# A change to a kernel

A Trainium2 kernel in raw Bass. Each change is traced through the code before it is run; then its result is given, and at the end why.

## The inputs

From the reference program:

~~~python
kernel_name = 'mk_seq_postln_d2_jaxref_r4_8a5948'
~~~

The reference program's inputs, by name, type and shape:

~~~text
L0_attn_x: float32 [4, 1024, 256]
L0_attn_Wq: float32 [256, 256]
L0_attn_Wk: float32 [256, 256]
L0_attn_Wv: float32 [256, 512]
L0_attn_Wg: float32 [256, 512]
L0_attn_Wgk1: float32 [256, 16]
L0_attn_Wgk2: float32 [16, 256]
L0_attn_bgk2: float32 [256]
L0_attn_Wo: float32 [512, 256]
L0_attn_rms_w: float32 [128]
L0_ffn_ln_gamma: float32 [256]
L0_ffn_ln_beta: float32 [256]
L0_ffn_router_w: float32 [8, 256]
L0_ffn_gate_up_w: float32 [8, 1536, 256]
L0_ffn_down_w: float32 [8, 256, 768]
L0_ffn_shared_gate_up_w: float32 [512, 256]
L0_ffn_shared_down_w: float32 [256, 256]
L1_attn_Wq: float32 [512, 256]
L1_attn_bq: float32 [512]
L1_attn_Wk: float32 [512, 256]
L1_attn_bk: float32 [512]
L1_attn_Wv: float32 [256, 256]
L1_attn_bv: float32 [256]
L1_attn_Wo: float32 [256, 256]
L1_attn_bo: float32 [256]
L1_attn_head_norm_w: float32 [16, 16]
L1_attn_lq1: float32 [16, 16]
L1_attn_lk1: float32 [16, 16]
L1_attn_lq2: float32 [16, 16]
L1_attn_lk2: float32 [16, 16]
L1_ffn_Wr: float32 [256, 8]
L1_ffn_Wi: float32 [8, 256, 256]
L1_ffn_Wo: float32 [8, 256, 256]
~~~

## The kernel

This version passes the check below. Parts that the changes do not touch are left out, as marked.

~~~python
from collections import namedtuple
from contextlib import ExitStack
import numpy as np
import concourse.bass as bass
from concourse import mybir
F32 = mybir.dt.float32
BF16 = mybir.dt.bfloat16
F32R = mybir.dt.float32r
I32 = mybir.dt.int32
U32 = mybir.dt.uint32
NT = 71
ALU = mybir.AluOpType
# ... lines 13 to 16 left out
class Step:
    def __init__(self, sem):
        self.sem, self.n = sem, 0
    def on(self, ins):
        ins.then_inc(self.sem, 1)
        self.n += 1
        return self.n
# ... lines 24 to 40 left out
def layernorm_stats(e, step, ST, MV, tiles):
# ... lines 42 to 44 left out
    for i in range(len(tiles)):
        e.wait_ge(step.sem, first + i)
        a = e.bn_aggr(MV[:, i, :], ST[:, i, :])
    return a
def rsqrt(e, step, K, dst, src, tmp, scale, col):
    n = step.on(e.activation(tmp, src, ACT.Ln, bias=K.EPS[:, col:col + 1], scale=scale))
    e.wait_ge(step.sem, n)
    return e.activation(dst, tmp, ACT.Exp, scale=-0.5)
# ... lines 53 to 58 left out
def gla(nc, A, K, PS, D, own):
    ctx = ExitStack()
    S = GLA(K.banks[0])
# ... lines 62 to 86 left out
    ST8 = sb("S", [128, 2, 2, 4, 128])
# ... lines 88 to 129 left out
    def pool(e):
        for d, z in ((XG, 1.0), (QG, 0.0), (KZ, 0.0), (AT, 0.0), (ST8, 0.0), (NALL, 0.0)):
            e.memset(d[:], z).then_inc(S.g_cleared, 1)
        for t in range(9):
            u = t - 1
            if t < 8:
                for h in HALF:
# ... lines 137 to 141 left out
                    e.tensor_tensor(KG[:, h, :].rearrange("p (c s) -> p c s", s=64), KD[:, h, :].rearrange("p (c s) -> p c s", s=64),
                                    lastc, ALU.mult).then_inc(S.kg, 1)
                for b in QUAD:
# ... lines 145 to 147 left out
                    e.tensor_tensor(SG[:, b, :], SG[:, b, :], RMS[:], ALU.mult).then_inc(S.sg, 1)
            if t > 0:
# ... lines 150 to 153 left out
                e.wait_ge(own.pool.sem, n)
                e.tensor_tensor(nav[:, :, u, :], nav[:, :, u, :], BET[:].unsqueeze(1).to_broadcast([128, 4, 256]), ALU.add).then_inc(S.nr, 1)
    def act(e):
        def explog():
            e.preload_act_table_set("natural_log_exp_and_others")
        for t in range(9):
            u = t - 1
            bank = turned[t]
            if t == 0:
                e.wait_ge(S.g_xt0, 16)
                e.activation(XTH[:], XTS[0][:], ACT.Copy).then_inc(S.xhi, 1)
                e.wait_ge(S.g_ld_w, 64)
                for n in "qkvg":
                    e.activation(WH[n][0][:], raw[n], ACT.Copy).then_inc(S.whi, 1)
            if t < 8:
# ... lines 169 to 173 left out
                e.activation(XG[0:16, :], PS[0:16, bank[0], :], ACT.Copy).then_inc(S.xg, 1)
                explog()
                for p in HALF:
                    kb, c = bank[5 + p], slice(512 * p, 512 * p + 512)
# ... lines 178 to 183 left out
                    e.wait_ge(own.act.sem, n)
                    n = own.act.on(e.activation(GE[:, c], GA[:, c], ACT.Exp, scale=-1.0))
                    e.wait_ge(own.act.sem, n)
                    e.activation(GA[:, c], GE[:, c], ACT.Ln, bias=K.EPS[:, 2:3]).then_inc(S.ga, 1)
                for b in QUAD:
# ... lines 189 to 191 left out
                    e.activation(V[:, b, :], PS[:, bank[(7, 0, 5, 6)[b]], :], ACT.Copy).then_inc(S.vv, 1)
            if t > 0:
                for b in QUAD:
# ... lines 195 to 199 left out
                    e.activation(YT[:, 4 * b:4 * b + 4, :], PS[:, bank[(7, 0, 5, 6)[b]], :].rearrange("p (h s) -> p h s", h=4), ACT.Copy).then_inc(S.yt, 1)
            if t < 8:
                for h in HALF:
                    kb = bank[(7, 0)[h]]
# ... lines 204 to 207 left out
                    e.activation(EP[:, h, :], PS[:, kb, :], ACT.Exp).then_inc(S.ep, 1)
                    if t > 0:
                        e.wait_ge(S.kd, 2 * t)
                    e.activation(EM[:, h, :], PS[:, kb, :], ACT.Exp, scale=-1.0).then_inc(S.em, 1)
# ... lines 212 to 225 left out
            if t < 8:
# ... lines 227 to 232 left out
                if t < 7:
                    e.wait_ge(xt_ld[(t + 1) % 2], nth(t + 1))
                    e.wait_ge(S.pe_g, 4 * t + 4)
                    e.activation(XTH[:], XTS[(t + 1) % 2][:], ACT.Copy).then_inc(S.xhi, 1)
# ... lines 237 to 239 left out
            if t < 8:
                for b in QUAD:
                    for hd in QUAD:
# ... lines 243 to 245 left out
                        if b + hd:
                            e.wait_ge(own.act.sem, n)
                        n = own.act.on(e.activation(SQ[:], PS[:, bank[(3, 4, 7, 0)[b]], 128 * hd:128 * hd + 128], ACT.Square, accum_out=SS[:, 4 * b + hd:4 * b + hd + 1]))
                e.wait_ge(own.act.sem, n)
                rsqrt(e, own.act, K, SR[:], SS[:], SL[:], 1.0 / 128, 0).then_inc(S.sr, 1)
    def dve(e):
        ln_free = [0]
        for t in range(9):
# ... lines 254 to 262 left out
            if t < 8:
# ... lines 264 to 270 left out
                for h in HALF:
# ... lines 272 to 287 left out
                    e.tensor_tensor(KD[:, h, :], PS[:, bank[3 + h], :], EM[:, h, :], ALU.mult).then_inc(S.kd, 1)
# ... lines 289 to 296 left out
            if t < 8:
                for h in HALF:
                    for p in HALF:
# ... lines 300 to 310 left out
                        a.then_inc(S.at, 1)
            if t > 0:
# ... lines 313 to 315 left out
                e.wait_ge(own.dve.sem, n)
# ... lines 317 to 331 left out
            if t < 8:
                for c in HALF:
                    if c == 1 and t > 0:
                        turn_out()
                    for h in HALF:
                        for b in QUAD:
# ... lines 338 to 344 left out
                            e.scalar_tensor_tensor(out=ST8[:, 1 - c, h, b, :], in0=ST8[:, c, h, b, :], scalar=ecol,
                                                   in1=PS[:, bank[5 + h], 128 * b:128 * b + 128], op0=ALU.mult, op1=ALU.add).then_inc(S.ss, 1)
# ... lines 347 to 361 left out
    def pe(e):
# ... lines 363 to 365 left out
        for t in range(9):
# ... lines 367 to 442 left out
            if t < 8:
# ... lines 444 to 460 left out
                for b in QUAD:
# ... lines 462 to 468 left out
                    else:
                        e.wait_ge(S.at, 4 * t + b - 1)
# ... lines 471 to 473 left out
                for b in QUAD:
                    e.wait_ge(S.at, 4 * t + 4)
# ... lines 476 to 492 left out
            if t < 8:
                for c in HALF:
                    if c == 1 and t > 0:
                        turn_out()
                    for h in HALF:
# ... lines 498 to 502 left out
                        for b in QUAD:
                            for hh in HALF:
                                hd = 2 * h + hh
# ... lines 506 to 508 left out
                    for b in QUAD:
                        for h in HALF:
# ... lines 511 to 514 left out
                            for hh in HALF:
                                hd = 2 * h + hh
# ... lines 517 to 536 left out
class Vector:
    def __init__(self, e, step):
        self.e, self.step, self.n = e, step, 0
    def wait(self):
        if self.n:
            self.e.wait_ge(self.step.sem, self.n)
    def put(self, ins):
        self.n = self.step.on(ins)
# ... lines 545 to 551 left out
UP8 = lambda m: m.unsqueeze(2).to_broadcast([128, 32, 8])
# ... lines 553 to 555 left out
def choose_after(v, K, C):
    b3 = [128, 32, 8]
    def top(m, oh, r):
        v.red(m[:], C.PB[:], ALU.max)
        v.tt(C.T8[:], C.PB[:], UP8(m[:]), ALU.is_equal)
        v.tt(C.T8[:], C.T8[:], K.IREV[:].unsqueeze(1).to_broadcast(b3), ALU.mult)
# ... lines 562 to 565 left out
    v.put(v.e.reciprocal(C.R1[:], C.M2[:]))
    v.tt(C.PB[:], C.PB[:], UP8(C.R1[:]), ALU.mult)
    top(C.M1, C.OH, C.R1)
    v.wait()
    v.put(v.e.scalar_tensor_tensor(out=C.PB[:], in0=C.OH[:], scalar=-2.0, in1=C.PB[:], op0=ALU.mult, op1=ALU.add))
    top(C.M2, C.LG, C.R1)
def choice(sb, tag):
    t = [sb(n + tag, [128, 32, 8]) for n in ("LG", "PB", "OH", "T8")] + [sb(n + tag, [128, 32]) for n in ("M1", "M2", "R1")]
    return namedtuple("Choice", "LG PB OH T8 M1 M2 R1")(*t)
# ... lines 575 to 577 left out
def moe(nc, A, K, PS, D, own, before):
    ctx = ExitStack()
    S = MOE(K.banks[1])
    sb = lambda n, s, d=F32: ctx.enter_context(nc.sbuf_tensor(n, s, d))
# ... lines 582 to 584 left out
    WALL = sb("WALL", [128, 8 * 4608])
# ... lines 586 to 602 left out
    at = lambda c, n, k: WALL[:, 7 * 4608 + c:7 * 4608 + c + n].rearrange("p (k n) -> p k n", k=k)
    SGU, SNT, SDN, SHS, XR0 = at(0, 1024, 2), at(1024, 1024, 2), at(2048, 512, 2), at(2560, 1024, 2), at(3584, 1024, 4)
# ... lines 605 to 610 left out
    ctx.close()
    def sp(e):
# ... lines 613 to 617 left out
        def expert(x, c0=0, c1=4608):
            e.dma_start(WALL[:, 4608 * x + c0:4608 * x + c1], A["we"][x][:, c0:c1]).then_inc(S.m_ld_we, 16)
# ... lines 620 to 657 left out
    def pool(e):
# ... lines 659 to 664 left out
        clear(e, K, K.banks[0], 1)
    def act(e):
        leave(e, K, before)
        def turned(t):
            for k in HALF:
# ... lines 670 to 672 left out
                e.activation(SNT[:, k, :], PS[:, k, :], ACT.Copy).then_inc(S.snt, 1)
# ... lines 674 to 691 left out
        for s in range(NT + 1):
            if s > 0:
# ... lines 694 to 697 left out
                e.activation(HB[:, 768:1536], PS[:, b0:b0 + 2, :].rearrange("p k s -> p (k s)")[:, 0:768], ACT.Copy).then_inc(S.ht, 1)
# ... lines 699 to 704 left out
    def dve(e):
        leave(e, K, before)
        v = Vector(e, own.dve)
        def hidden(t):
            for f in HALF:
# ... lines 710 to 713 left out
                e.tensor_tensor(SHS[:, f, :], PS[:, 3 + 2 * f, :], SU, ALU.mult).then_inc(S.shs, 1)
        def added(t):
            for p in HALF:
                kb = (7, 0)[p] if t == 0 else 6 + p
                e.wait_ge(S.pe_sdn, 2 * t + p + 1)
                e.wait_ge(xr_ld[t % 2], nth(t))
                e.tensor_tensor(XR[t % 2][:, 2 * p:2 * p + 2, :], XR[t % 2][:, 2 * p:2 * p + 2, :],
                                PS[:, kb, :].rearrange("p (b d) -> p b d", b=2), ALU.add).then_inc(S.sxa, 1)
# ... lines 722 to 728 left out
        e.tensor_tensor(CC, C.OH[:], C.LG[:], ALU.add).then_inc(S.chosen, 1)
# ... lines 730 to 736 left out
        for x in range(8):
            n = own.dve.on(e.tensor_tensor_scan(INC[:, :, x], ONE[:, 0:32], TOT[:, :, x], 0.0, ALU.mult, ALU.add))
# ... lines 739 to 741 left out
        v.put(e.tensor_tensor(C32, INC[:, 31, :].unsqueeze(2).to_broadcast([128, 8, 32]), CNT[:, 0:32].unsqueeze(1).to_broadcast([128, 8, 32]), ALU.is_gt))
        v.red(TL[:], C32, ALU.add)
        v.wait()
        v.put(e.tensor_tensor_scan(IT[:], ONE[:, 0:8], TL[:], 0.0, ALU.mult, ALU.add))
# ... lines 746 to 750 left out
        v.put(e.scalar_tensor_tensor(out=POS, in0=BT[:].unsqueeze(1).to_broadcast([128, 32, 8]), scalar=128.0, in1=POS, op0=ALU.mult, op1=ALU.add))
        for k, oh in enumerate((C.OH, C.LG)):
            v.tt(C.T8[:], oh[:], POS, ALU.mult)
# ... lines 754 to 757 left out
        v.tt(CT, IT[:].unsqueeze(1).to_broadcast([128, 72, 8]), CNT[:, 32:104].unsqueeze(2).to_broadcast([128, 72, 8]), ALU.is_le)
        v.red(TE[:], CT, ALU.add)
        v.wait()
        v.put(e.tensor_scalar(TE[:], TE[:], 7.0, 4608.0, ALU.min, ALU.mult))
# ... lines 762 to 766 left out
        v.put(e.reciprocal(GT[0][:], GT[1][:]))
        v.tt(GT[1][:], C.R1[:], GT[0][:], ALU.mult)
# ... lines 769 to 779 left out
        for s in range(NT + 1):
            if s < NT:
# ... lines 782 to 787 left out
                e.tensor_tensor(HI, gu[:, 768:1536], SI[:], ALU.mult).then_inc(S.hh, 1)
# ... lines 789 to 795 left out
    def pe(e):
# ... lines 797 to 799 left out
        def turn(t):
            for k in HALF:
                if t > 0:
                    e.wait_ge(S.snt, 2 * t - 1 + k)
                if t == 2 and k == 0:
                    e.wait_ge(S.sxa, 2)
                for b in QUAD:
                    a = e.transpose(PS[:, k, 128 * b:128 * b + 128], nav[:, b, t, 128 * k:128 * k + 128], idn[:])
                a.then_inc(S.pe_snt, 1)
# ... lines 809 to 820 left out
        def down(t):
            e.wait_ge(S.shs, 2 * t + 2)
            for p in HALF:
                kb = (7, 0)[p] if t == 0 else 6 + p
                if t == 0 and p == 1:
                    e.wait_ge(S.snt, 3)
                elif t == 1:
# ... lines 828 to 831 left out
                elif t > 1:
                    e.wait_ge(S.sxa, 2 * t - 1 + p)
                for j in HALF:
                    b = 2 * p + j
                    for f in HALF:
                        a = e.matmul(PS[:, kb, 256 * j:256 * j + 256], SHS[:, f, 128 * b:128 * b + 128], SDN[:, f, :], start=f == 0, stop=f == 1)
                a.then_inc(S.pe_sdn, 1)
        turn(0)
        up(0)
        turn(1)
# ... lines 842 to 848 left out
        for t in range(1, 8):
            if t < 7:
                turn(t + 1)
# ... lines 852 to 854 left out
        def turn_rows(s):
# ... lines 856 to 858 left out
            elif s == 0:
# ... lines 860 to 908 left out
def feed(n):
    if n < 6:
        g, i = 0, n
    else:
        g, i = (n - 6) // 7 + 1, (n - 6) % 7
        if g == 8:
            return "turn", 7, 0
        if i == 2:
            return "turn", g - 1, 0
        i -= i > 2
    return ("sum", g, i) if i < 4 else (("root", "norm")[i - 4], g, 0)
def rope(nc, A, K, PS, D, own, before):
    ctx = ExitStack()
    S = ROPE(K.banks[0])
    sb = lambda n, s, d=F32: ctx.enter_context(nc.sbuf_tensor(n, s, d))
# ... lines 924 to 949 left out
    ctx.close()
    def sp(e):
# ... lines 952 to 973 left out
        for i in range(32):
# ... lines 975 to 978 left out
            if i % 4 == 3:
                b, q = i // 8, i // 4 % 2
                e.wait_ge(S.r_val, i // 2 + 1)
                e.dma_start(D.VP[b][:, 4 * q:4 * q + 4, :], VS[q][:]).then_inc(vs_st[q], 16)
        store(31)
    def pool(e):
# ... lines 985 to 995 left out
        clear(e, K, K.banks[1], 2)
# ... lines 997 to 1007 left out
    def act(e):
        leave(e, K, before)
        def bring(n):
            what, g, _ = feed(n)
# ... lines 1012 to 1014 left out
            if what == "turn":
                c = slice(512 * g, 512 * g + 512)
                for k in HALF:
                    e.wait_ge(S.pe_rx, 2 * g + k + 1)
                    e.activation(XH[:, k, c], PS[:, 6 + k, :], ACT.Copy).then_inc(S.r_xhi, 1)
        def high(i):
# ... lines 1021 to 1023 left out
            e.activation(PP[i % NP][:, 0, :, :], TT[i % NP][:, 0:2, :], ACT.Copy).then_inc(S.r_hi, 1)
# ... lines 1025 to 1028 left out
        for i in HALF:
            e.activation(SQW[i], WW[i], ACT.Square).then_inc(S.r_sqw, 1)
            n = own.act.on(e.activation(BQK[i], BQK[i], ACT.Abs))
        e.wait_ge(own.act.sem, n)
        e.sem_inc(S.r_ab, 1)
        for i in HALF:
            e.activation(WWH[i][:], WW[i], ACT.Copy).then_inc(S.r_wwhi, 1)
        e.wait_ge(S.r_mxw, 4)
        n = own.act.on(e.activation(RW[:], MW[:], ACT.Ln, scale=256.0))
        e.wait_ge(own.act.sem, n)
        e.activation(RW[:], RW[:], ACT.Exp, scale=0.5).then_inc(S.r_rtw, 1)
# ... lines 1040 to 1043 left out
        e.activation(CS[1][:], CS[0][:], ACT.Copy, scale=CQ[:, 1:2]).then_inc(S.r_cs, 1)
        e.wait_ge(S.r_cs, 1)
        e.activation(CS[0][:], CS[0][:], ACT.Copy, scale=CQ[:, 0:1]).then_inc(S.r_cs, 1)
        e.activation(WVH[:], WV1[:], ACT.Copy).then_inc(S.r_vhi, 1)
# ... lines 1048 to 1053 left out
    def dve(e):
        leave(e, K, before)
        def bring(n):
            what, g, i = feed(n)
            xs = [X[:, 4 * g + j, :] for j in range(4)]
            if what == "sum":
                t = 4 * g + i
                for k in HALF:
# ... lines 1062 to 1070 left out
                    e.scalar_tensor_tensor(out=X[:, t, :], in0=YG[z][:], scalar=GT[k][:, t:t + 1],
                                           in1=(XL[g % 2][:, i, :], X[:, t, :])[k], op0=ALU.mult, op1=ALU.add).then_inc(S.r_cmb, 1)
# ... lines 1073 to 1078 left out
            if what == "turn":
# ... lines 1080 to 1101 left out
        n = own.dve.on(e.scalar_tensor_tensor(out=BD[:], in0=RW[:], scalar=1e-15, in1=MB[:], op0=ALU.add, op1=ALU.add))
        e.wait_ge(own.dve.sem, n)
        n = own.dve.on(e.reciprocal(CQ[:], BD[:]))
        e.scalar_tensor_tensor(out=K.SCL[:], in0=BD[:, 0:1], scalar=0.25 * 2.0 / LARGEST / LARGEST, in1=BD[:, 1:2], op0=ALU.mult, op1=ALU.mult)
        e.wait_ge(own.dve.sem, n)
        e.tensor_scalar(CQ[:], CQ[:], LARGEST / 2.0 ** 0.5, None, ALU.mult).then_inc(S.r_cq, 1)
# ... lines 1108 to 1115 left out
        for i in range(32):
            b, qi, c, hf = place(i)
            ka = 2 * (i % 3)
            for h in HALF:
                for o, f in ((0, h), (1, 1 - h)):
# ... lines 1121 to 1124 left out
                    a = e.scalar_tensor_tensor(out=TT[i % NP][:, 2 * o + h, :], in0=PS[:, ka + o, :], scalar=BB[:, qi, 2 * c + o:2 * c + o + 1],
                                               in1=CS[qi][:, f, 512 * hf:512 * hf + 512], op0=ALU.add, op1=ALU.mult)
# ... lines 1127 to 1131 left out
            if i % 4 == 3:
                j = i // 4
                for h in HALF:
# ... lines 1135 to 1139 left out
                    e.tensor_tensor(
                        VS[hf][:, 2 * h:2 * h + 2, 0:272].rearrange("p i (h d) -> p i h d", d=17)[:, :, :, 0:16],
                        PS[:, 6 + h, :].rearrange("p (i h d) -> p i h d", i=2, d=16),
                        BV[:].rearrange("p (h d) -> p h d", d=16).unsqueeze(1).to_broadcast([128, 2, 16, 16]), ALU.add).then_inc(S.r_val, 1)
        low(31)
    def pe(e):
        leave(e, K, before)
        idn = K.IDN
        def bring(n):
            what, g, _ = feed(n)
            if what == "turn":
                for k in HALF:
# ... lines 1152 to 1154 left out
                    elif g > 1:
# ... lines 1156 to 1167 left out
        for i in range(32):
# ... lines 1169 to 1184 left out
            if i % 4 == 3:
                j = i // 4
                for h in HALF:
# ... lines 1188 to 1190 left out
                    elif j == 5:
# ... lines 1192 to 1199 left out
                    a.then_inc(S.pe_val, 1)
    def done(e):
        e.wait_ge(K.cleared, 2)
        e.wait_ge(S.r_lo, 32)
        e.wait_ge(S.r_val, 16)
        for z in range(NP):
            e.wait_ge(pp_st[z], 16 * ((32 - z + NP - 1) // NP))
        for s in vs_st:
# ... lines 1208 to 1214 stand in the diff
def attention(nc, A, K, PS, D, own, before, keep):
    ctx = ExitStack()
    S = ATT(K.banks[1])
    s4 = lambda n, s, d=F32: keep.enter_context(nc.sbuf_tensor(n, s, d))
    sb = lambda n, s, d=F32: ctx.enter_context(nc.sbuf_tensor(n, s, d))
    X = K.X
    NE = 4
    IDB, MR = s4("IDB", [128, 128], BF16), s4("MR", [128, 128], BF16)
    WO1 = s4("WO1", [128, 2, 256])
    BO, HN = s4("BO", [128, 256]), s4("HN", [128, 2])
    L1, L2, NL = s4("L1", [128, 16]), s4("L2", [128, 16]), s4("NL", [128, 16])
    NM = [s4(f"NM{i}", [128, 2, 2, 2, 8]) for i in range(2)]
    MP = [s4(f"MP{i}", [32, 2, 128], F16) for i in range(2)]
# ... lines 1228 to 1234 stand in the diff
    KS = [sb(f"KS{i}", [128, 2, 1024], F16) for i in range(4)]
    VP = [sb(f"VP{i}", [128, 8, 288]) for i in range(2)]
    E = sb("E", [128, NE, 4, 512])
    LQ = OB[:].rearrange("p i d -> p (i d)").rearrange("p (a d) -> p a d", d=256)
    OTT = OB[:].rearrange("p i d -> p (i d)").rearrange("p (k s) -> p k s", k=2)
    li = 0.8 - 0.6 * 1.0
    ctx.close()
    qk_ld = (S.a_qk0, S.a_qk1, S.a_qk2, S.a_qk3)
    row_ld = (S.a_row0, S.a_row1, S.a_row2, S.a_row3)
    vp_ld = (S.a_vp0, S.a_vp1)
# ... lines 1245 to 1249 left out
    unit_of = dict(zip(slots, range(19)))
    NU = len(units)
    blocks = [(p, kt) for p in HALF for kt in range(4 * p + 4)]
    def tail(w):
        return (w - 9) // 8 if w >= 9 and w % 8 == 1 else None
    turns = {}
    order = []
    def turn(key, sem, value):
        n = len(order)
        turns[key] = (2 * (n % 2), order[n - 2] if n > 1 else None)
        order.append((sem, value))
    for w in range(-2, 32):
        for s in range(24):
            if w + 2 < 32 and s in unit_of:
                turn(("max", w + 2, s), S.mx, NU * (w + 2) + unit_of[s] + 1)
# ... lines 1265 to 1271 stand in the diff
                    for k in HALF:
                        turn(("join", b, k), S.pj, 2 * b + k + 1)
                if s in (8, 13):
                    q = s // 13
# ... lines 1276 to 1282 stand in the diff
        turn(("out", 3, q), S.op, 7 + q)
    pairs_free = order[-2:]
    pv = lambda k: PS[:, k:k + 2, :]
    flat2 = lambda k: pv(k).rearrange("p k s -> p (k s)")
    singles = (4, 5, 6)
    def span(m):
        p, kt = blocks[m % 12]
        q0 = max(128 * kt, 512 * p)
        return p, kt, q0, 512 * p + 512 - q0
    def sp(e):
        before.done(e)
        e.dma_start(E[:, 0, 0, 0:128], A["c_mrc"]).then_inc(S.a_ld_m, 16)
# ... lines 1295 to 1298 left out
        def fetch(v):
            b, g = v // 8, v % 8
            if v > 3:
                e.wait_ge(S.pe_av, 12 * (v - 3))
# ... lines 1303 to 1308 left out
        def put_rows(v):
            e.wait_ge(S.mlow, v + 1)
# ... lines 1311 to 1314 left out
        def values(b):
            if b > 1:
                e.wait_ge(S.pe_av, 96 * (b - 1))
            e.dma_start(VP[b % 2][:], D.VP[b]).then_inc(vp_ld[b % 2], 16)
# ... lines 1319 to 1330 left out
    def pool(e):
        before.done(e)
        for i in (1, 3):
            for x in HALF:
                e.memset(KS[i][64 * x + 32:64 * x + 64], MAXUNIT).then_inc(S.ones_k, 1)
        e.wait_ge(S.ones_k, 8)
        e.wait_ge(S.a_ld_w, 48)
        for b in QUAD:
# ... lines 1339 to 1344 stand in the diff
            e.tensor_tensor(OA[b % 2][:, :, 32 * g:32 * g + 32].rearrange("p i (h d) -> p i h d", d=16), O1[:], O2[:], ALU.add).then_inc(S.oa, 1)
        def square(b, i):
            e.wait_ge(S.oa, 8 * b + 8)
            if b > 0:
                e.wait_ge(S.pe_op, 2 * b)
            else:
                e.wait_ge(S.lam2, 2)
            e.tensor_tensor(OB[:, i, :], OA[b % 2][:, i, :], OA[b % 2][:, i, :], ALU.mult).then_inc(S.sq1, 1)
        def scale(b, i):
            oh = OA[b % 2][:].rearrange("p i (h d) -> p (i h) d", d=16)
            e.wait_ge(S.rt, b + 1)
            e.tensor_tensor(oh[:, 16 * i:16 * i + 16, :], oh[:, 16 * i:16 * i + 16, :],
                            MS[:, 16 * i:16 * i + 16].unsqueeze(2).to_broadcast([128, 16, 16]), ALU.mult).then_inc(S.osc1, 1)
        for w in range(32):
            for s in range(24):
                m = 12 * w + s // 2
                p, kt, q0, n = span(m)
                if s % 2 and q0 == 128 * kt:
# ... lines 1363 to 1377 stand in the diff
        for i in (0, 2, 4, 6):
            scale(3, i)
    def roots(e, b):
        e.wait_ge(S.ms, b + 1)
        rsqrt(e, own.act, K, MS[:], MS[:], ML[:], 1.0 / 16, 1).then_inc(S.rt, 1)
    def join_out(e, b):
        for k in HALF:
            kb, _ = turns["join", b, k]
            e.wait_ge(S.pe_pj, 2 * b + k + 1)
            e.wait_ge(S.ms, b + 1)
            e.activation(OTT[:, k, :], flat2(kb), ACT.Copy).then_inc(S.pj, 1)
    def root4(e, b, q):
        e.wait_ge(S.mv4, 2 * b + q + 1)
        rsqrt(e, own.act, K, K.RS[:, 0:4], K.MV[:, 0:4, 1], K.LV[:, 0:4], 1.0, 0).then_inc(S.rs4, 1)
    def act(e):
        before.done(e)
        e.preload_act_table_set("natural_log_exp_and_others")
        e.activation(IDB[:], K.IDN[:], ACT.Copy).then_inc(S.idb, 1)
        e.wait_ge(S.a_ld_m, 16)
        e.activation(MR[:], E[:, 0, 0, 0:128], ACT.Copy).then_inc(S.mr, 1)
        for i, (d, s) in enumerate(((L1, S.lam1), (L2, S.lam2))):
            e.wait_ge(s, (1, 2)[i])
            e.activation(d[:], d[:], ACT.Exp).then_inc(S.lamx, 1)
        def put_rows(v):
            kb, _ = turns["rows", v]
            e.wait_ge(S.pe_nm, v + 1)
            if v > 1:
                e.wait_ge(row_ld[v % 4 - 2], 64 * ((v - 2) // 4 + 1))
            e.activation(MP[v % 2][:, 0, :], PS[0:32, kb, 0:128], ACT.Copy, scale=-1.0 / MAXUNIT).then_inc(S.mhi, 1)
        for w in range(-2, 32):
            for s in range(24):
                if w >= 0:
                    m = 12 * w + s // 2
                    p, kt, q0, n = span(m)
                    for x in HALF:
                        i = 48 * w + 2 * s + x
                        e.wait_ge(S.pe_sc, i + 1)
                        if m >= NE:
                            e.wait_ge(S.pe_av, m - NE + 1)
                        elif i == 0:
                            e.wait_ge(S.mr, 1)
                        e.activation(E[:, m % NE, 2 * (s % 2) + x, 0:n], PS[:, singles[i % 3], 0:n], ACT.Exp, scale=K.SCL[:]).then_inc(S.ex, 1)
                    if s == 11:
                        e.wait_ge(S.pe_av, 12 * w + 4)
# ... lines 1422 to 1430 stand in the diff
                    if s == 5:
                        join_out(e, b)
                    if s in (10, 15):
# ... lines 1434 to 1454 stand in the diff
            e.wait_ge(S.sq2, 4)
        e.tensor_reduce(MS[:], OB[:].rearrange("p i (h d) -> p (i h) d", d=16), AX, ALU.add).then_inc(S.ms, 1)
    def out_add(e, b, q):
        kb, _ = turns["out", b, q]
        t0 = 8 * b + 4 * q
        e.wait_ge(S.pe_op, 2 * b + q + 1)
        e.wait_ge(S.bo, b + 1)
        e.tensor_tensor(X[:, t0:t0 + 4, :], X[:, t0:t0 + 4, :], pv(kb).rearrange("p k (i d) -> p (k i) d", i=2), ALU.add).then_inc(S.op, 1)
        e.wait_ge(S.op, 2 * b + q + 1)
        layernorm_stats(e, own.dve, K.ST, K.MV, [X[:, t0 + i, :] for i in range(4)]).then_inc(S.mv4, 1)
    def norm_x(e, b, q):
        xs = [X[:, 8 * b + 4 * q + i, :] for i in range(4)]
        e.wait_ge(S.rs4, 2 * b + q + 1)
        layernorm_apply(e, K, xs, xs)[-1].then_inc(S.xd, 1)
    def dve(e):
# ... lines 1470 to 1474 left out
        n = own.dve.on(e.tensor_tensor(LQ[:, 0, :], LQ[:, 0, :], LQ[:, 1, :], ALU.mult))
        e.tensor_tensor(LQ[:, 2, :], LQ[:, 2, :], LQ[:, 3, :], ALU.mult).then_inc(S.lam2, 1)
        e.wait_ge(own.dve.sem, n)
# ... lines 1478 to 1481 left out
        n = own.dve.on(e.scalar_tensor_tensor(out=NL[:], in0=L2[:], scalar=-li, in1=L1[:], op0=ALU.add, op1=ALU.subtract))
        e.wait_ge(own.dve.sem, n)
        e.wait_ge(S.a_ld_w, 48)
        for k in HALF:
            e.tensor_scalar(WO1[:, k, :], WO1[:, k, :], HN[:, k:k + 1], 1.0 - li, ALU.mult, ALU.mult).then_inc(S.hnw, 1)
        def maximum(v, s):
            u = unit_of[s]
            parts = units[u]
            i, y, c0, n = parts[0]
            kb, _ = turns["max", v, s]
            nm = NM[v % 2][:, int(i > 3 and c0 == 0)]
            e.wait_ge(S.pe_mx, NU * v + u + 1)
            if v > 1 and u == 0:
                e.wait_ge(S.pe_nm, v - 1)
            both = nm.rearrange("p x y i -> p (x y) i")
            if len(parts) == 1:
                src, dst = pv(kb)[:, :, 0:n], nm[:, :, y, i]
            elif len(parts) == 2:
                src, dst = flat2(kb).rearrange("p (j s) -> p j s", j=4), both[:, :, i]
            else:
                src, dst = flat2(kb).rearrange("p (j t s) -> p j t s", j=4, t=2), both[:, :, 0:8:4]
            e.tensor_reduce(dst, src, AX, ALU.max).then_inc(S.mx, 1)
        def put_rows(v):
            kb, _ = turns["rows", v]
            e.wait_ge(S.mhi, v + 1)
            e.scalar_tensor_tensor(out=MP[v % 2][:, 1, :], in0=PS[0:32, kb, 0:128], scalar=-1.0 / MAXUNIT, in1=MP[v % 2][:, 0, :],
                                   op0=ALU.mult, op1=ALU.subtract).then_inc(S.mlow, 1)
        def combine(v):
# ... lines 1510 to 1533 stand in the diff
                    if s in (8, 13):
                        out_add(e, b, s // 13)
                    if s in (12, 17):
# ... lines 1537 to 1544 stand in the diff
        e.wait_ge(S.ot0, v + 1)
        e.wait_ge(S.ot1, v + 1)
        for i in range(8):
            a = e.transpose(PS[:, kb + i // 4, 128 * (i % 4):128 * (i % 4) + 128], OT[:, 128 * i:128 * i + 128], K.IDN[:])
        a.then_inc(S.pe_hd, 1)
    def pe_join(e, b):
        for k in HALF:
            kb, free = turns["join", b, k]
            e.wait_ge(*free)
            e.wait_ge(S.osc1, 8 * b + (8 if b < 3 else 4))
            if b == 3:
                e.wait_ge(S.osc2, 4)
            for i in range(8):
                a = e.transpose(PS[:, kb + i // 4, 128 * (i % 4):128 * (i % 4) + 128], OA[b % 2][:, i, 128 * k:128 * k + 128], K.IDN[:])
            a.then_inc(S.pe_pj, 1)
    def pe_out(e, b, q):
        kb, free = turns["out", b, q]
        e.wait_ge(*free)
        e.wait_ge(S.pj, 2 * b + 2)
        e.wait_ge(S.hnw, 2)
        for i in QUAD:
            t = 4 * q + i
            o = PS[:, kb + i // 2, 256 * (i % 2):256 * (i % 2) + 256]
            for k in HALF:
                a = e.matmul(o, OTT[:, k, 128 * t:128 * t + 128], WO1[:, k, :], start=k == 0, stop=k == 1)
# ... lines 1570 to 1594 stand in the diff
            q, k = QS[v % 4], KS[v % 4]
            if free:
                e.wait_ge(*free)
            e.wait_ge(qk_ld[v % 4], 128 * (v // 4 + 1))
            for z, (i, y, c0, n) in enumerate(parts):
                for x in HALF:
                    r = slice(64 * x, 64 * x + 48)
                    a = e.matmul(PS[:, kb + x, n * z:n * z + n], q[r, y, 128 * i:128 * i + 128], k[r, y, c0:c0 + n], start=True, stop=True, skip_group_check=True)
            if c0 + n < 128 * (i + 1):
                a.then_inc(S.pe_mx, 1)
        def masks(v, s):
            parts = units[unit_of[s]]
            kb, _ = turns["max", v, s]
            i, y, c0, n = parts[0]
            if c0 + n < 128 * (i + 1):
                return
            if v == 0 and unit_of[s] < 9:
                e.wait_ge(S.idb, 1)
                e.wait_ge(S.mr, 1)
            for x in HALF:
                o = PS[:, kb + x, 0:n * len(parts)].rearrange("p (z s) -> p z s", s=n)[:, :, n - 128:n]
                a = e.matmul(o, IDB[:], MR[:].unsqueeze(1).to_broadcast([128, len(parts), 128]), start=False, stop=True, skip_group_check=True)
            a.then_inc(S.pe_mx, 1)
        def put_rows(v):
            kb, free = turns["rows", v]
            e.wait_ge(*free)
            e.wait_ge(S.mxc, v + 1)
            e.transpose(PS[0:32, kb, 0:128], NM[v % 2][:, 0].rearrange("p x y i -> p (x y i)"), K.IDN[:]).then_inc(S.pe_nm, 1)
        for w in range(-2, 32):
            for s in range(24):
                if w >= 0:
                    m = 12 * w + s // 2
                    p, kt, q0, n = span(m)
                    y = s % 2
                    for x in HALF:
                        i = 48 * w + 2 * s + x
                        r = slice(64 * x, 64 * x + 50)
                        if i > 2:
                            e.wait_ge(S.ex, i - 2)
                        e.wait_ge(row_ld[w % 4], 64 * (w // 4 + 1))
                        if i == 0:
                            e.wait_ge(S.ones_k, 8)
                        e.matmul(PS[:, singles[i % 3], 0:n], KS[w % 4][r, y, 128 * kt:128 * kt + 128], QS[w % 4][r, y, q0:q0 + n],
# ... lines 1638 to 1650 stand in the diff
                    pe_heads(e, w - 1)
                if tail(w) is not None:
                    b = tail(w)
                    if s == 5:
                        pe_join(e, b)
                    if s in (8, 13):
                        pe_out(e, b, s // 13)
# ... lines 1658 to 1664 stand in the diff
    return stage, namedtuple("Parts", parts)(**parts)
MIX = group("""x_ld_w x_ld_r x_st0 x_st1 pe_tx tx zhi zlo pe_jn chi clo pe_lg2 lgs2 probs2 wts1 wts2 comb pe_y yadd mv5 rs5 yn""")
def mix(nc, A, K, PS, D, own, out, at, keep):
    S = MIX(K.banks[2])
    T = at.S
    X, OA, OB = K.X, at.OA, at.OB
    sb = lambda n, s, d=F32: keep.enter_context(nc.sbuf_tensor(n, s, d))
    RW2 = sb("RW2", [128, 2, 8])
# ... lines 1673 to 1688 left out
    for i, (what, n, k) in enumerate(kinds):
# ... lines 1690 to 1693 left out
    def free_of(key):
        bank, i = uses[key]
        return kinds[i - 3] if i > 2 else (T.ex, 32 * 48 - 2 + i)
    def sp(e):
        e.wait_ge(T.pe_av, 384)
# ... lines 1699 to 1707 left out
    def act(e):
        def turned(n, k):
            bank, _ = uses["x", n, k]
# ... lines 1711 to 1713 left out
            if k == 0:
# ... lines 1715 to 1717 left out
                else:
                    e.wait_ge(T.pe_pj, 6)
            e.activation(xf[:, k, :], PS[:, bank, :], ACT.Copy).then_inc(S.tx, 1)
            if k == 1:
                e.wait_ge(S.tx, 2 * n + 2)
                e.activation(ZH[:, :, c], xf, ACT.Copy).then_inc(S.zhi, 1)
        def join(x):
            bank, _ = uses["join", x, 0]
            e.wait_ge(S.pe_jn, x + 1)
            e.activation(CH[:, :, x, :], PS[:, bank, :].rearrange("p (m o) -> p m o", m=2), ACT.Copy).then_inc(S.chi, 1)
        for n in range(6):
            turned(n, 0)
            turned(n, 1)
            if n == 3:
                at.roots(e, 3)
# ... lines 1733 to 1735 left out
        at.join_out(e, 3)
        at.root4(e, 3, 0)
        at.root4(e, 3, 1)
# ... lines 1739 to 1746 left out
    def dve(e):
# ... lines 1748 to 1752 left out
        def join(x):
            bank, _ = uses["join", x, 0]
            e.wait_ge(S.chi, x + 1)
            e.tensor_tensor(CL[:, :, x, :], PS[:, bank, :].rearrange("p (m o) -> p m o", m=2), CH[:, :, x, :].bitcast(F32), ALU.subtract).then_inc(S.clo, 1)
        def square(i):
            e.wait_ge(T.oa, 32)
            e.wait_ge(T.pe_op, 6)
            e.tensor_tensor(OB[:, i, :], OA[1][:, i, :], OA[1][:, i, :], ALU.mult).then_inc(T.sq2, 1)
        def scale(i):
            oh = OA[1][:].rearrange("p i (h d) -> p (i h) d", d=16)
            e.wait_ge(T.rt, 4)
            e.tensor_tensor(oh[:, 16 * i:16 * i + 16, :], oh[:, 16 * i:16 * i + 16, :],
                            at.MS[:, 16 * i:16 * i + 16].unsqueeze(2).to_broadcast([128, 16, 16]), ALU.mult).then_inc(T.osc2, 1)
        for n in range(6):
            turned(n)
            join(n)
            if n in (1, 2):
                square(4 * n - 3)
                square(4 * n - 1)
                if n == 2:
                    at.means(e, 3)
            if n in (4, 5):
                scale(4 * n - 15)
                scale(4 * n - 13)
        join(6)
        join(7)
        at.out_add(e, 3, 0)
        at.norm_x(e, 3, 0)
        at.out_add(e, 3, 1)
        at.norm_x(e, 3, 1)
# ... lines 1783 to 1790 left out
        v.tt(C.OH[:], C.OH[:], UP8(C.M1[:]), ALU.mult)
        v.tt(C.LG[:], C.LG[:], UP8(C.M2[:]), ALU.mult)
        v.tt(COMB[:], C.OH[:], C.LG[:], ALU.add)
        v.wait()
        for n in range(8):
            for i in QUAD:
                t = 4 * n + i
                for ep in QUAD:
                    g = 16 * n + 4 * i + ep
                    e.wait_ge(S.pe_y, g + 1)
                    for j in HALF:
                        if 2 * ep + j:
                            v.wait()
                        a = e.scalar_tensor_tensor(out=X[:, t, :], in0=PS[:, g % 7, 256 * j:256 * j + 256], scalar=COMB[:, t, 2 * ep + j:2 * ep + j + 1],
                                                   in1=X[:, t, :], op0=ALU.mult, op1=ALU.add)
# ... lines 1806 to 1814 left out
            else:
                e.wait_ge(T.pe_op, 8)
            layernorm_apply(e, K, xs, [YO[n % 2][:, i, :] for i in range(4)])[-1].then_inc(S.yn, 1)
    def pe(e):
        idn = K.IDN
        def turned(n, k):
            bank, _ = uses["x", n, k]
            e.wait_ge(*free_of(("x", n, k)))
            e.wait_ge(T.xd, n + 1)
# ... lines 1824 to 1826 left out
        def join(x):
            bank, _ = uses["join", x, 0]
# ... lines 1829 to 1834 left out
        def logits(n):
            e.wait_ge(S.tx, 2 * n + 2)
            if n == 0:
                e.wait_ge(T.ot1, 32)
                e.wait_ge(S.x_ld_r, 16)
            for i in QUAD:
                for k in HALF:
                    a = e.matmul(pl[:, 4 * n + i, :], XF[n % 2][:, k, 128 * i:128 * i + 128], RW2[:, k, :], start=k == 0, stop=k == 1)
            a.then_inc(S.pe_lg2, 1)
        for n in range(6):
# ... lines 1845 to 1852 stand in the diff
        at.pe_join(e, 3)
        at.pe_out(e, 3, 0)
        at.pe_out(e, 3, 1)
        for n in (6, 7):
            turned(n, 0)
            turned(n, 1)
        for n in (6, 7):
            logits(n)
        for n in range(8):
            for i in QUAD:
                ts = slice(128 * (4 * n + i), 128 * (4 * n + i) + 128)
                for ep in QUAD:
                    g = 16 * n + 4 * i + ep
                    if g == 0:
                        for s, val in (*at.pairs_free, *last_free):
# ... lines 1868 to 1875 left out
                    a.then_inc(S.pe_y, 1)
    return namedtuple("Stage", "pe dve act pool sp")(pe, dve, act, lambda e: None, sp)
def program(nc, A, out):
    with ExitStack() as ctx:
        PS = ctx.enter_context(nc.psum_tensor("PS", [128, 8, 512], F32))
        sb = lambda n, s, d=F32, c=ctx: c.enter_context(nc.sbuf_tensor(n, s, d))
        small = dict(IDN=sb("IDN", [128, 128]), EPS=sb("EPS", [128, 4]), ST=sb("ST", [128, 4, 6]), MV=sb("MV", [128, 4, 2]),
                     LV=sb("LV", [128, 4]), RS=sb("RS", [128, 4]), IREV=sb("IREV", [128, 8]), SCL=sb("SCL", [128, 1]),
# ... lines 1884 to 1890 stand in the diff
        dram = lambda n, s, d=F32: nc.dram_tensor(n, s, d, kind="Internal").ap()
        D = dict(XS=dram("xs_sorted", (128 * NT, 256)), YS=dram("ys_sorted", (128 * NT, 256)), XR=dram("x_resid", (128, 32, 256)),
                 PARTS=dram("parts", (2, 4, 2, 4, 128, 1024), F16), VP=dram("values", (4, 128, 8, 288)))
        D = namedtuple("Dram", D)(**D)
        own = {n: Step(ctx.enter_context(nc.semaphore(f"own_{n}"))) for n in ("dve", "act", "pool")}
        own = namedtuple("Own", own)(**own)
        st_gla = gla(nc, A, K, PS, D, own)
        st_moe = moe(nc, A, K, PS, D, own, st_gla)
# ... lines 1899 to 1905 left out
        with nc.Block() as block:
            @block.sync
            def _(e):
# ... lines 1909 to 1911 left out
            def _(e):
# ... lines 1913 to 1915 left out
            def _(e):
# ... lines 1917 to 1919 left out
            def _(e):
# ... lines 1921 to 1923 left out
            def _(e):
# ... lines 1925 to 1991 left out
~~~

## The check

Each version is built for the chip and then run in the instruction-level simulator with its race detector on. The run must end, and the outputs must be finite and agree with the reference within bounds. A version can fail by a data race, a semaphore race, a deadlock, NaN or inf, wrong values, a read of memory that it has not written, or a refusal by the build. The simulator fills memory that was never written with NaN and refuses most reads of bytes that still belong to an earlier tile. The race detector takes semaphore waits and drains, with what follows from them, as order. Queue order serves between TensorE's matmuls and transposes, except in the row-tile case below; on another engine it does not order a compute instruction's write after an earlier compute instruction's read, whatever the distance. It also counts as data races, when nothing orders them, two engines on one PSUM bank and 32-partition quadrant, reads included; two matmuls from different row tiles of one tiling mode into one bank and quadrant; and two Pool instructions in which different Q7 cores both read or both write the same 16 partitions, the cores being counted from each operand's start partition. A wait on an engine's compute instruction covers its earlier compute instructions. Most reads of SBUF or PSUM bytes last written under another tensor's name are refused, padding included.

## Change 1, to the kernel above

~~~diff
--- before.py
+++ after.py
@@ -1208,7 +1208,7 @@
             e.wait_ge(s, 64)
     return namedtuple("Stage", "pe dve act pool sp done")(pe, dve, act, pool, sp, done)
 ATT = group("""a_ld_m a_ld_w a_ld_lq a_qk0 a_qk1 a_qk2 a_qk3 a_row0 a_row1 a_row2 a_row3 a_vp0 a_vp1
-    pe_mx mx mxc pe_nm mhi mlow pe_sc ex sel pe_av ot0 ot1 pe_hd hd oa sq1 sq2 ms rt osc1 osc2 pe_pj pj pe_op op mv4 rs4 xd
+    pe_mx mx mxc pe_nm mhi mlow pe_sc ex sel pe_av ot0 ot1 pe_hd ohs rcp nlr hd oa sq1 sq2 ms rt osc1 osc2 pe_pj pj pe_op op mv4 rs4 xd
     ones_k lam1 lam2 lamx nlam hnw bo idb mr""")
 LAG = 2
 MAXUNIT = 2.0 ** 15
@@ -1228,7 +1228,8 @@
     OT = s4("OT", [128, 1024])
     OA = [s4(f"OA{i}", [128, 8, 256]) for i in range(2)]
     OB = s4("OB", [128, 8, 256])
-    RC = s4("RC", [128, 8, 4])
+    RC = s4("RC", [128, 8, 2, 2])
+    OH = [s4(f"OH{i}", [128, 8, 2, 2, 17]) for i in range(2)]
     O1, O2 = s4("O1", [128, 8, 2, 16]), s4("O2", [128, 8, 2, 16])
     MS, ML = s4("MS", [128, 128]), s4("ML", [128, 128])
     QS = [sb(f"QS{i}", [128, 2, 1024], F16) for i in range(4)]
@@ -1265,7 +1266,7 @@
             if w >= 1 and s == 2 and w + 1 < 32:
                 turn(("rows", w + 1), S.mlow, w + 2)
             if w >= 1 and s == 6:
-                turn(("heads", w - 1), S.hd, w)
+                turn(("heads", w - 1), S.ohs, w)
             if tail(w) is not None:
                 b = tail(w)
                 if s == 5:
@@ -1276,7 +1277,7 @@
                     turn(("out", b, q), S.op, 2 * b + q + 1)
         if w < 0:
             turn(("rows", w + 2), S.mlow, w + 3)
-    turn(("heads", 31), S.hd, 32)
+    turn(("heads", 31), S.ohs, 32)
     for k in HALF:
         turn(("join", 3, k), S.pj, 7 + k)
     for q in HALF:
@@ -1339,6 +1340,15 @@
             e.tensor_tensor(X[:, 8 * b:8 * b + 8, :], X[:, 8 * b:8 * b + 8, :], BO[:].unsqueeze(1).to_broadcast([128, 8, 256]), ALU.add).then_inc(S.bo, 1)
         def add_heads(v):
             b, g = v // 8, v % 8
+            b4 = [128, 8, 2, 16]
+            o = OH[v % 2]
+            e.wait_ge(S.rcp, v + 1)
+            e.tensor_tensor(RC[:, :, :, 1], RC[:, :, :, 1], NL[:, 2 * g:2 * g + 2].unsqueeze(1).to_broadcast([128, 8, 2]), ALU.mult).then_inc(S.nlr, 1)
+            if v > 0:
+                e.wait_ge(S.oa, v)
+            e.tensor_tensor(O1[:], o[:, :, :, 0, 0:16], RC[:, :, :, 0].unsqueeze(3).to_broadcast(b4), ALU.mult)
+            e.wait_ge(S.nlr, v + 1)
+            e.tensor_tensor(O2[:], o[:, :, :, 1, 0:16], RC[:, :, :, 1].unsqueeze(3).to_broadcast(b4), ALU.mult).then_inc(S.hd, 1)
             e.wait_ge(S.hd, v + 1)
             if b > 1 and g == 0:
                 e.wait_ge(S.pe_pj, 2 * (b - 1))
@@ -1363,15 +1373,13 @@
                     e.wait_ge(S.ex, 4 * m + 4)
                     e.affine_select(out=E[:, m % NE, :, 0:128], in_=E[:, m % NE, :, 0:128], pattern=[[0, 4], [1, 128]],
                                     compare_op=ALU.is_ge, fill=0.0, base=0, channel_multiplier=-1).then_inc(S.sel, 1)
-                if w >= 1 and s == 6:
+                if w >= 1 and s == 10:
                     add_heads(w - 1)
                 if w >= 8 and w % 8 == 0:
-                    if 7 <= s < 15:
-                        square(w // 8 - 1, s - 7)
-                    if s >= 20:
-                        scale(w // 8 - 1, s - 20)
-                if tail(w) is not None and s < 4:
-                    scale(tail(w), 4 + s)
+                    if 11 <= s < 19:
+                        square(w // 8 - 1, s - 11)
+                if tail(w) is not None and s < 8:
+                    scale(tail(w), s)
         add_heads(31)
         for i in (0, 2, 4, 6):
             square(3, i)
@@ -1422,9 +1430,13 @@
                         if w > 0:
                             e.wait_ge(S.pe_hd, w)
                         e.activation(OT[:, 0:512], PS[:, 7, :], ACT.Copy).then_inc(S.ot0, 1)
-                if w >= 1 and s == 2 and w + 1 < 32:
+                if w >= 1 and s == 3:
+                    second_half(e, w - 1)
+                if w >= 1 and s == 8:
+                    take_heads(e, w - 1)
+                if w >= 1 and s == 4 and w + 1 < 32:
                     put_rows(w + 1)
-                if w >= 8 and w % 8 == 0 and s == 18:
+                if w >= 8 and w % 8 == 0 and s == 22:
                     roots(e, w // 8 - 1)
                 if tail(w) is not None:
                     b = tail(w)
@@ -1434,21 +1446,24 @@
                         root4(e, b, s // 15)
             if w < 0:
                 put_rows(w + 2)
-    def heads(e, v):
-        g = v % 8
+        second_half(e, 31)
+        take_heads(e, 31)
+    def second_half(e, w):
+        e.wait_ge(S.pe_av, 12 * w + 12)
+        if w > 0:
+            e.wait_ge(S.pe_hd, w)
+        e.activation(OT[:, 512:1024], PS[:, 7, :], ACT.Copy).then_inc(S.ot1, 1)
+    def take_heads(e, v):
         kb, _ = turns["heads", v]
-        ov = flat2(kb).rearrange("p (i h m d) -> p i h m d", i=8, h=2, m=2)
-        rc4 = RC[:].rearrange("p i (h m) -> p i h m", m=2)
-        b4 = [128, 8, 2, 16]
         e.wait_ge(S.pe_hd, v + 1)
-        n = own.dve.on(e.reciprocal(rc4, ov[:, :, :, :, 16]))
-        e.wait_ge(own.dve.sem, n)
-        n = own.dve.on(e.tensor_tensor(rc4[:, :, :, 1], rc4[:, :, :, 1], NL[:, 2 * g:2 * g + 2].unsqueeze(1).to_broadcast([128, 8, 2]), ALU.mult))
-        e.wait_ge(own.dve.sem, n)
+        if v > 1:
+            e.wait_ge(S.hd, v - 1)
+        e.activation(OH[v % 2][:].rearrange("p i h m d -> p (i h m) d"), flat2(kb).rearrange("p (j d) -> p j d", d=32)[:, :, 0:17], ACT.Copy).then_inc(S.ohs, 1)
+    def denominators(e, v):
+        e.wait_ge(S.ohs, v + 1)
         if v > 0:
-            e.wait_ge(S.oa, v)
-        e.tensor_tensor(O1[:], ov[:, :, :, 0, 0:16], rc4[:, :, :, 0].unsqueeze(3).to_broadcast(b4), ALU.mult)
-        e.tensor_tensor(O2[:], ov[:, :, :, 1, 0:16], rc4[:, :, :, 1].unsqueeze(3).to_broadcast(b4), ALU.mult).then_inc(S.hd, 1)
+            e.wait_ge(S.hd, v)
+        e.reciprocal(RC[:], OH[v % 2][:, :, :, :, 16]).then_inc(S.rcp, 1)
     def means(e, b):
         e.wait_ge(S.sq1, 8 * b + (8 if b < 3 else 4))
         if b == 3:
@@ -1510,24 +1525,17 @@
             nm = NM[v % 2][:].rearrange("p c x y i -> p c (x y) i")
             e.wait_ge(S.mx, NU * v + NU)
             e.tensor_tensor(nm[:, 0, :, 4:8], nm[:, 0, :, 4:8], nm[:, 1, :, 4:8], ALU.max).then_inc(S.mxc, 1)
-        def second_half(w):
-            e.wait_ge(S.pe_av, 12 * w + 12)
-            if w > 0:
-                e.wait_ge(S.pe_hd, w)
-            e.tensor_copy(OT[:, 512:1024], PS[:, 7, :]).then_inc(S.ot1, 1)
         for w in range(-2, 32):
             for s in range(24):
-                if w >= 1 and s == 3:
-                    second_half(w - 1)
                 if w + 2 < 32 and s in unit_of:
                     maximum(w + 2, s)
                     if unit_of[s] == NU - 1:
                         combine(w + 2)
                 if w >= 1 and s == 2 and w + 1 < 32:
                     put_rows(w + 1)
-                if w >= 1 and s == 6:
-                    heads(e, w - 1)
-                if w >= 8 and w % 8 == 0 and s == 16:
+                if w >= 1 and s == 9:
+                    denominators(e, w - 1)
+                if w >= 8 and w % 8 == 0 and s == 20:
                     means(e, w // 8 - 1)
                 if tail(w) is not None:
                     b = tail(w)
@@ -1537,8 +1545,7 @@
                         norm_x(e, b, s // 17)
             if w < 0:
                 put_rows(w + 2)
-        second_half(31)
-        heads(e, 31)
+        denominators(e, 31)
     def pe_heads(e, v):
         kb, free = turns["heads", v]
         e.wait_ge(*free)
@@ -1570,25 +1577,30 @@
         a.then_inc(S.pe_op, 1)
     def pe(e):
         before.done(e)
-        def products(m):
+        def products(m, half):
             w = m // 12
             b, g = w // 8, w % 8
             p, kt, q0, n = span(m)
-            if kt == 0:
-                if p == 1:
-                    e.wait_ge(S.ot0, w + 1)
-                elif w > 0:
-                    e.wait_ge(S.ot1, w)
-            if q0 == 128 * kt:
-                e.wait_ge(S.sel, 8 * w + kt + 1)
-            else:
-                e.wait_ge(S.ex, 4 * m + 4)
-            e.wait_ge(vp_ld[b % 2], 16 * (b // 2 + 1))
+            if half == 0:
+                if kt == 0:
+                    if p == 1:
+                        e.wait_ge(S.ot0, w + 1)
+                    elif w > 0:
+                        e.wait_ge(S.ot1, w)
+                if q0 == 128 * kt:
+                    e.wait_ge(S.sel, 8 * w + kt + 1)
+                else:
+                    e.wait_ge(S.ex, 4 * m + 4)
+                e.wait_ge(vp_ld[b % 2], 16 * (b // 2 + 1))
+            elif n <= 256:
+                return
+            c0, c1 = (256 * half, min(n, 256 * half + 256))
             for jj in QUAD:
                 hd = 2 * g + jj // 2
-                a = e.matmul(PS[32 * jj:32 * jj + 32, 7, 512 - n:512], VP[b % 2][:, kt, 17 * hd:17 * hd + 32],
-                             E[:, m % NE, jj, 0:n], start=kt == 0, stop=True, skip_group_check=True)
-            a.then_inc(S.pe_av, 1)
+                a = e.matmul(PS[32 * jj:32 * jj + 32, 7, 512 - n + c0:512 - n + c1], VP[b % 2][:, kt, 17 * hd:17 * hd + 32],
+                             E[:, m % NE, jj, c0:c1], start=kt == 0 and half == 0, stop=True, skip_group_check=True)
+            if c1 == n:
+                a.then_inc(S.pe_av, 1)
         def maximum(v, s):
             parts = units[unit_of[s]]
             kb, free = turns["max", v, s]
@@ -1638,13 +1650,9 @@
                                  start=True, stop=True).then_inc(S.pe_sc, 1)
                 if w + 2 < 32 and s in unit_of:
                     maximum(w + 2, s)
-                if s % 2:
-                    if w + 2 < 32:
-                        for z in (s - 1, s):
-                            if z in unit_of:
-                                masks(w + 2, z)
-                    if w >= 0 and m >= LAG:
-                        products(m - LAG)
+                    masks(w + 2, s)
+                if w >= 0 and m >= LAG:
+                    products(m - LAG, s % 2)
                 if w >= 1 and s == 2 and w + 1 < 32:
                     put_rows(w + 1)
                 if w >= 1 and s == 6:
@@ -1658,7 +1666,9 @@
             if w < 0:
                 put_rows(w + 2)
         for m in range(384 - LAG, 384):
-            products(m)
+            products(m, 0)
+            products(m, 1)
+        pe_heads(e, 31)
     stage = namedtuple("Stage", "pe dve act pool sp")(pe, dve, act, pool, sp)
     parts = dict(S=S, OA=OA, OB=OB, MS=MS, turns=turns, pairs_free=pairs_free, roots=roots, join_out=join_out, root4=root4, means=means, out_add=out_add,
                  norm_x=norm_x, pe_heads=pe_heads, pe_join=pe_join, pe_out=pe_out)
@@ -1845,8 +1855,6 @@
             turned(n, 0)
             turned(n, 1)
             join(n)
-            if n == 0:
-                at.pe_heads(e, 31)
             logits(n)
         join(6)
         join(7)
@@ -1884,7 +1892,7 @@
                      GT=[sb(f"GT{i}", [128, 32]) for i in range(2)], PI=[sb(f"PI{i}", [128, 32], U32) for i in range(2)])
         first = ExitStack()
         small.update(NALL=sb("NALL", [128, 32, 256], F32, first), LGA=sb("LGA", [128, 32, 8], F32, first), X=None,
-                     banks=[[ctx.enter_context(nc.semaphore(f"s{i}_{j}")) for j in range(n)] for i, n in enumerate((57, 51, 22))],
+                     banks=[[ctx.enter_context(nc.semaphore(f"s{i}_{j}")) for j in range(n)] for i, n in enumerate((57, 53, 22))],
                      left=ctx.enter_context(nc.semaphore("left")), cleared=ctx.enter_context(nc.semaphore("cleared")),
                      scattered=ctx.enter_context(nc.semaphore("scattered")), fetched=[ctx.enter_context(nc.semaphore(f"fetched{i}")) for i in range(2 * AHEAD + 2)])
         K = namedtuple("Kept", small)(**small)
~~~

### Trace

1. Hunks in order.
 - ATT gains `ohs`, `rcp` and `nlr`.
 - `RC` becomes [128, 8, 2, 2]. Two `OH` tiles [128, 8, 2, 2, 17] are added.
 - The "heads" turns are freed by `S.ohs` instead of `S.hd`.
 - Pool `add_heads` takes over the NL product and the O1 and O2 products. It moves from s == 6 to s == 10.
 - Pool `square` moves to s 11..18. All eight `scale` calls move to the tail window, s 0..7.
 - Act takes `second_half` (s 3) and `take_heads` (s 8). Its `put_rows` moves from 2 to 4, and `roots` from 18 to 22.
 - DVE keeps only `denominators` (s 9), and `means` moves to 20.
 - PE `products` is split into halves, `masks` follows each `maximum`, and `pe_heads(31)` moves from mix into attention.
 - Semaphore bank 1 grows from 51 to 53.

2. Semaphore count. The first line of names has 13. The second has 10 up to `pe_av`, 10 from `ot0` to `sq2`, and 11 from `ms` to `xd`. The third has 9. The sum is 53, which equals the new constant. The three banks hold 57 + 53 + 22 = 132, and the Trainium skill gives 256 per NeuronCore.

3. `OH` and `RC`. Does anything read them early or overwrite them late?
 - `take_heads(v)` writes OH[v%2] after `pe_hd >= v+1`, and for v > 1 after `hd >= v-1`. For v=2 that is hd 1, Pool's last product of v=0, which itself followed rcp 1, so both readers have finished.
 - `denominators(v)` waits ohs v+1 and hd v, so RC is free.
 - Pool waits `rcp`, multiplies RC[...,1], and waits `nlr` before O2. The O1 product reads only RC[...,0].
 - O1 and O2 are rewritten after `oa >= v`.
 - NL was written on DVE before the first reciprocal, so `rcp` covers it.
 - Pool touches only SBUF here, because Act has moved the PSUM data out. Each buffer is ordered.

4. Split products. For kt=0, n=512: half 0 writes columns 0:256 with start=True, and half 1 writes 256:512 with start=False. By the Trainium skill's PSUM page, the start clears the written bits over the whole bank and quadrant, so half 1 overwrites. For kt=1, p=0, n=384: half 0 covers 128:384 and half 1 covers 384:512, and both accumulate. With n of 256 or 128, c1 == n in half 0, so `pe_av` rises once and half 1 returns. The count stays 12 per w.

5. Bank 7 turnover. The product 12w+11 has n=128 and is issued at (w+1, s=2). Act `second_half(w)` at s=3 waits 12w+12. PE's next kt=0 product comes at s=4 and waits ot1. Scores for s=3 and s=4 are issued before that wait, so Act can reach the copy. No cycle here.

6. `put_rows` on Act at s=4. DVE waits at s=2 for mhi. The nearest PE turn that needs `mlow` comes two turns after "rows", no earlier than the maximum at s=4. The scores of s=4 precede that maximum, so Act finishes its exponentials and runs `put_rows`. The chain resolves.

7. "heads" at s=6, freed at Act s=8. Two turns after heads is at the earliest s=8, and the scores of s=8 precede it on PE. Act, DVE s=9 and Pool s=10 follow in that order. Pool's next diagonal select is at s=17 (m=12w+8), so the wait at s=10 blocks no product that Act needs first.

8. `square`, `means` and `roots` in w=8. Pool `add_heads(7)` at s=10 gives oa 8. The squares run at s=11..18, `means` at s=20 waits sq1 8, and `roots` at s=22 waits ms 1. Pool then waits rt 1 in w=9. This order is forward in every loop.

9. `scale` in the tail window. tail(9) = 0. Pool now runs `scale(0, s)` for s=0..7 in w=9, each raising osc1 by 1. PE at w=9, s=5 runs `pe_join(e, 0)`, which holds `e.wait_ge(S.osc1, 8 * b + (8 if b < 3 else 4))`, that is osc1 >= 8. Earlier, four scales ran in w=8 (s 20..23) and four in w=9 (s 0..3), so the eighth needed only selects up to s=3. Does the eighth scale now depend on PE work behind that wait?

10. Pool at w=9, s=7. m = 12·9 + 3 = 111, p=0, kt=3, q0=384 = 128·3, and s is odd. The select runs before the scale of the same s, with `e.wait_ge(S.ex, 4 * m + 4)`, that is ex >= 448. The scales of s=0..6 have brought osc1 to 7 only.

11. Who can bring ex to 448? Act raises ex for i after `pe_sc >= i+1`, and the last one is i=447, belonging to s=7 (48·9 + 14 + 1). PE blocked at s=5 has issued scores only to i = 432 + 10 + 1 = 443, so pe_sc is 444. The scores of s=6 and s=7 (i=444..447) stand after `pe_join` in the same PE queue. The loop over s is in program order and the score matmuls open each iteration.

12. Closing the cycle: PE waits osc1 8. Pool's eighth scale stands behind a wait for ex 448. Act waits pe_sc 445. PE cannot issue that score until the join passes. No other printed increment of osc1 exists; mix's scales raise `osc2`. Every schedule reaches this point, since all four links are semaphore waits or in-queue order.

13. Remaining places. `pe_heads(31)` after the last products waits ot0 and ot1 32 from Act's closing `second_half`, and then `take_heads(31)` follows; no fault is seen. The masks directly after their maximum keep the same bank pair in one queue. OH adds 2·8·68·4 = 4352 bytes per partition; the full total cannot be formed from the printed lines.

14. Weighing. The buffer handovers close on `hd`, `ohs`, `rcp` and `nlr`, and the split products keep their counts. The join wait in w=9 against the scale at s=7 is a certain circular wait. The run is expected to stop there, with no earlier fault found in w 0..8.

Verdict before the run: it deadlocks (chance of passing: 4 in 100).

### Result

The version deadlocked.

~~~text
DeadlockException: Deadlock detected!
simulate(): machine quiescent with 35 timeline(s) still parked — deadlock:
  core 0 I-13955: parked on SemWait { wait: SyncWait { sync_type: semaphore, id: 170, ant_name: Some("s1_13"), wait_mode: sem_ge_imm, wait_value: Some(215), wait_reg: None }, receive_overhead_ns: 7 }
  core 0 I-2098: parked on SemWait { wait: SyncWait { sync_type: semaphore, id: 177, ant_name: Some("s1_20"), wait_mode: sem_ge_imm, wait_value: Some(448), wait_reg: None }, receive_overhead_ns: 35 }
[cut]
~~~

## Trying a fix

Steps 10 to 12 found it. Counting ATT's names, `s1_20` is `ex`: its 448 is Pool's select at w=9, s=7. `s1_13` is `pe_mx`: 215 = 19·11 + 6 is a DVE maximum starved behind the join. The eighth scale must precede that select.

~~~diff
--- before.py
+++ after.py
@@ -1379,6 +1379,7 @@
                     if 11 <= s < 19:
                         square(w // 8 - 1, s - 11)
-                if tail(w) is not None and s < 8:
-                    scale(tail(w), s)
+                if tail(w) is not None and s < 4:
+                    scale(tail(w), 2 * s)
+                    scale(tail(w), 2 * s + 1)
         add_heads(31)
         for i in (0, 2, 4, 6):
~~~

Two scales per step finish at s=3. The select before them at w=9 needs ex 440, while PE issues 444 scores before its join. The same margin holds at w=17 and w=25, and osc1 still rises by eight per batch. All scales still wait on `rt`, raised by Act at s=22 of the preceding w. What remains is a fault hidden after w=9, in the closing part or in mix's left-out lines; the printed handovers show none. Chance of passing: 84 in 100.

The patched version passed the check.

The run confirms that the join gets its count and that no fault was hidden behind the stop; the patched version was not run on a chip. The patch cures the fault and keeps all eight scales in the tail window, giving up only their spread of one per slot. "The eighth scale must precede that select" is too strong: by reading alone, as this was not run, the join's turns, `pe_join` and `join_out` could instead move together to s = 8, where they still stand ahead of the first `pe_out`. The try's sentences on `osc1` rising by eight and on `rt` hold for batches 0 to 2 only: batch 3 raises `osc1` by four, and its `rt` comes from `at.roots(e, 3)` in mix's Act.

## Why change 1 failed

The deciding rule comes from the code: semaphore waits and in-order queues form a circle. Before the change four scales ran in w = 8 at s = 20 to 23 and the other four at s = 0 to 3 of the tail window. Every select ahead of the eighth therefore needed only scores that PE issues before the join at s = 5. A chip would hang as well (not run), since the Trainium skill's page on debugging hangs names unsatisfiable semaphore waits as a cause.

The trace in hindsight. The forecast of a deadlock was right, and steps 9 to 11 decided it.

Step 12 is false in "Act waits pe_sc 445": `join_out(e, b)` at s = 5 holds Act on `pe_pj` 1 before it reaches i = 444. The cycle stands either way, because only the blocked join would raise `pe_pj`. Step 13 is loose: only `ot1` comes from Act's closing `second_half`, while `ot0` 32 is raised by the copy at w = 31, s = 11. Nothing turns on it.

Steps 6 and 7 place turns by slots whose list is left out. The patched version completes with those lines unchanged. It also passes with the handovers of step 3, the split products of steps 4 and 5, and `pe_heads(31)` of step 13 as they were, which settles them for this check.

To carry over. When work on one engine is moved to later loop slots, compare the slot of its last increment with the slot where another engine waits for the full count. Then check whether any wait ahead of that increment, on its own engine or on one that it depends on, needs work queued behind that consumer.
